# A change to a kernel

A Trainium2 kernel in raw Bass. Each change is traced through the code before it is run; then its result is given, and at the end why.

## The inputs

From the reference program:

~~~python
kernel_name = 'mk_gnn_resnorm_d1_gnn_r32_0fced4'
_drawn_inputs = setup_inputs
def setup_inputs(seed: int=0):
    np.random.seed(seed)
    _w = jnp.asarray
    def _rec_inputs():
        import jax
        import jax.numpy as jnp
        _gk = jax.random.key(seed)
        x = -6.415e-05 + 1 * jax.random.normal(jax.random.fold_in(_gk, 1), (625, 512), jnp.float32)
        _s = jax.random.randint(jax.random.fold_in(_gk, 2), (10000,), 0, 625, jnp.int32)
        _d = jax.random.randint(jax.random.fold_in(_gk, 3), (10000,), 0, 625, jnp.int32)
        _loop = jnp.arange(625, dtype=jnp.int32)
        src = jnp.concatenate([_s, _d, _loop])
        dst = jnp.concatenate([_d, _s, _loop])
        _o = jnp.argsort(dst, stable=True)
        src = src[_o]
        dst = dst[_o]
        edge_type_8 = jax.random.randint(jax.random.fold_in(_gk, 12), (20625,), 0, 8, jnp.int32)
        return (x, src, dst, edge_type_8)
    x, src, dst, edge_type_8 = _rec_inputs()
    def _L0_gnn_setup():
        import jax, jax.numpy as jnp
        import numpy as np
        N = 625
        E = 5000
        D = 512
        R = 8
        key = jax.random.key(seed)
        ks = jax.random.split(key, 8)
        inp = {'input': jax.random.normal(ks[0], (N, D), dtype=jnp.float32), 'heads': jax.random.randint(ks[1], (E,), 0, N), 'tails': jax.random.randint(ks[2], (E,), 0, N), 'rel': jax.random.randint(ks[3], (E,), 0, R), 'W_self': jax.random.normal(ks[4], (D, D), dtype=jnp.float32) * 0.03, 'b_self': jnp.zeros((D,), dtype=jnp.float32), 'W_rel': jax.random.normal(ks[5], (2 * R, D, D), dtype=jnp.float32) * 0.03, 'b_rel': jnp.zeros((2 * R, D), dtype=jnp.float32)}
        return inp
    _L0_gnn_all = _L0_gnn_setup()
    _L0_gnn_in = {k: v for k, v in _L0_gnn_all.items() if k in ('W_self', 'b_self', 'W_rel', 'b_rel')}
    del _L0_gnn_all
    return {'x': x, 'src': src, 'dst': dst, 'edge_type_8': edge_type_8, 'L0_gnn_W_self': _L0_gnn_in['W_self'], 'L0_gnn_b_self': _L0_gnn_in['b_self'], 'L0_gnn_W_rel': _L0_gnn_in['W_rel'], 'L0_gnn_b_rel': _L0_gnn_in['b_rel']}
def setup_inputs(seed=0):
    import zlib
    import numpy as np
    out = dict(_drawn_inputs(seed))
    spreads = {'L0_gnn_b_self': (0.0, 0.379), 'L0_gnn_b_rel': (0.0, 0.1)}
    factors = {}
    for name, (base, spread) in spreads.items():
        noise = np.random.default_rng([zlib.crc32(name.encode()), seed]).standard_normal(out[name].shape)
        drawn = base * np.exp(spread * noise) if base else spread * noise
        out[name] = jnp.asarray(drawn.astype(out[name].dtype))
    for name, factor in factors.items():
        out[name] = (out[name] * factor).astype(out[name].dtype)
    return out
~~~

## The kernel

This version passes the check below. Parts that the changes do not touch are left out, as marked.

~~~python
import concourse.bass as bass
from concourse import mybir
from contextlib import ExitStack
N = 625
D = 512
R = 8
E = 20625
P = 128
NB = (N + P - 1) // P
NP = NB * P
KD = D // P
LASTP = N - (NB - 1) * P
EP = 125
ET = E // EP
CH_T = 11
CHUNKS = 16
CH_E = CH_T * EP
CH_S = CH_E + CH_E % 2
CH_BUF = 8
CH_LAG = 2
SCANS = 4
SEED_LEAD = 3
SEEDS = 2 * NB - SEED_LEAD
NO_BUCKET = 200.0
TS = 3
TW = 210
HALVES = CAP_T = 2
CAP = CAP_T * P
BUCKETS = R * NB * TS
COLS = BUCKETS * HALVES
MAX_ROUNDS = (E + CAP - 1) // CAP
SINGLES = 2 * R
SLOTS = 10
G1 = 2
G2 = 4
RB = 3
BPP = 28
BATCHES = (G2 - G1) * BPP
ET_R = BATCHES * RB
RING_B = 7
B_MADE = [3, 3, 3, 3, 3, 3, 3, 3, 4, 0]
B_USED = [0, 3, 3, 3, 3, 3, 3, 3, 3, 4]
assert sum(B_MADE) == sum(B_USED) == BPP and G1 * CH_BUF == CHUNKS and CH_BUF + CH_LAG == 2 * NB
GPR = SINGLES * NB
UPR = R * NB
X_SCALE = 2.0
W_SCALE = 32.0
H_SCALE = X_SCALE * W_SCALE
EPS = 1e-5
# ... lines 50 to 52 left out
A_STEPS = [(kind, hb) for hb in range(NB) for kind in ("A01", "A2", "T")]
def build(nc, x, xt, src, dst, et, w_self, b_self, w, b, out):
    f32, f16, i32 = mybir.dt.float32, mybir.dt.float16, mybir.dt.int32
    ALU = mybir.AluOpType
    ACT = mybir.ActivationFunctionType
    AX = mybir.AxisListType
    ds = bass.ds
    key_row = nc.dram_tensor("key_row", (CHUNKS, EP, CH_T), f16, kind="Internal").ap()
    ctx = ExitStack()
    with ctx:
        def sb(name, shape, dt):
            return ctx.enter_context(nc.sbuf_tensor(name, shape, dt))
        def sem(name):
            return ctx.enter_context(nc.semaphore(name))
        Hb = sb("Hb", [P, SLOTS, NB, 2, D], f16)
        def slot_f32(s, parts=P):
            return Hb[0:parts, s, :, :, :].rearrange("p m h d -> p (m h d)").bitcast(f32)
        x_stage = slot_f32(6).rearrange("p (k n) -> p k n", k=KD)
# ... lines 71 to 76 left out
        kbuf = rank_raw[:, 0:CH_BUF * CH_S].rearrange("p (c e) -> p c e", c=CH_BUF)[:, :, 0:CH_E]
        AB = sb("AB", [P, 2, 2, NB * NP], f16)
        A = [AB[:, p, 0, :].rearrange("p (m n) -> p m n", m=NB) for p in range(2)]
        AT = [AB[:, p, 1, :].rearrange("p (m n) -> p m n", m=NB) for p in range(2)]
        AB_flat = AB[:, :, :, :].rearrange("p a b n -> p (a b n)")
        scan = AB_flat[0:BUCKETS, 0:2 * SCANS * CH_S].bitcast(f32).rearrange("p (c e) -> p c e", c=SCANS)[:, :, 0:CH_E]
        RT_W = 2 * P + COLS
        route = AB_flat[0:EP, 0:RING_B * RB * RT_W].rearrange("p (b t w) -> p b t w", b=RING_B, t=RB)
        XT = sb("XT", [P, KD, 2, NP], f16)
        wf = sb("wf", [P, 2, KD * D], f32)
        whl = sb("whl", [P, 2, 2, KD * D], f16)
        bias = sb("bias", [P, 2, D], f32)
# ... lines 89 to 95 left out
        si = sb("si", [EP, ET], i32)
        di = sb("di", [EP, ET], i32)
        ei = sb("ei", [EP, ET], i32)
# ... lines 99 to 113 left out
        ones = sb("ones", [P, 2], f16)
        zeros = sb("zeros", [P, P], f16)
        zero_f = sb("zero_f", [P, 1], f32)
        offset = sb("offset", [P, 1], f32)
        total = sb("total", [P, 1], f32)
        most = sb("most", [1, 1], f32)
        over = sb("over", [1, MAX_ROUNDS], f32)
        rounds_f = sb("rounds_f", [1, 1], f32)
        rounds_i = sb("rounds_i", [1, 1], i32)
        stats = sb("stats", [P, NB, 6], f32)
        mv = sb("mv", [P, NB, 2], f32)
        sd = sb("sd", [P, NB], f32)
        rstd = sb("rstd", [P, NB], f32)
        shift = sb("shift", [P, NB], f32)
        bank = [ctx.enter_context(nc.psum_tensor(f"bank{i}", [P, 512], f32)) for i in range(8)]
        b_rank, b_total, b_heads, b_tails = bank[6], bank[6][:, ET_R:ET_R + BUCKETS], bank[7], bank[5]
        b_h2, b_a = bank[5], bank[6]
        b_t = bank[7][:, 0:NP // 2].bitcast(f16).rearrange("p (m n) -> p m n", m=NB)
        edges_in = sem("edges_in")
        x_in = [sem(f"x_in{k}") for k in range(KD)]
        bself_in = sem("bself_in")
        w_in = [sem("w_in0"), sem("w_in1")]
        b_in = [sem("b_in0"), sem("b_in1")]
        key_out = sem("key_out")
        key_in = [sem(f"key_in{c}") for c in range(CH_BUF)]
        xn_in = sem("xn_in")
        out_done = sem("out_done")
        const_done = sem("const_done")
        const_step = sem("const_step")
        x_hi = sem("x_hi")
        x_lo = sem("x_lo")
        w_hi = sem("w_hi")
        w_lo = sem("w_lo")
        small = sem("small")
        key_done = sem("key_done")
        h_mm = sem("h_mm")
        h_seed = sem("h_seed")
        h_t = sem("h_t")
        h_hi = sem("h_hi")
        h_lo = sem("h_lo")
        mask_done = sem("mask_done")
        scan_done = sem("scan_done")
        m_done = sem("m_done")
        rank_mm = sem("rank_mm")
        total_done = sem("total_done")
# ... lines 159 to 182 left out
        def fin_at(rnd, m, n):
            return rnd * (6 * NB - 1) + (m * 6 + n)
        gates = sem("gates")
        block = ctx.enter_context(nc.Block())
        def gate(e):
            e.sem_inc(gates, 1)
        def rounds_loop(e):
            reg = e.alloc_register("rounds")
            e.reg_mov(reg, 1)
            return reg
        @block.sync
        def _(sp):
            for k in range(KD):
                sp.dma_start(x_stage[:, k, :], xt[:, k, :]).then_inc(x_in[k], 16)
                sp.dma_start(wf[:, 1, k * D:(k + 1) * D], w_self[:, k * D:(k + 1) * D]).then_inc(x_in[k], 16)
            sp.dma_start(wf[:, 0, :], w[0, :, :]).then_inc(w_in[0], 16)
            sp.dma_start(bself, b_self.to_broadcast([P, D])).then_inc(bself_in, 16)
            reg = rounds_loop(sp)
            def load_w(S, s, slot):
                sp.wait_ge(w_lo, KD * S)
                sp.dma_start(wf[:, slot, :], w[ds(s, 1), :, :].rearrange("a p n -> (a p) n"))\
                    .then_inc(w_in[slot], 16)
            with sp.Fori(0, reg) as rnd:
                with sp.Fori(0, G1) as it:
                    sp.wait_ge(key_out, 16)
                    sp.wait_ge(out_done, rnd * (16 * NB) + 1)
                    for c in range(CH_BUF):
                        sp.wait_ge(rank_mm, rnd * CHUNKS + it * CH_BUF + c + 1)
                        sp.dma_start(kbuf[:, c, :],
                                     key_row[ds(it * CH_BUF + c, 1), :, :]
                                     .rearrange("c p t -> c (p t)").to_broadcast([BUCKETS, CH_E]))\
                            .then_inc(key_in[c], 16)
                        if c == CH_BUF // 2 - 1:
                            load_w(rnd * SINGLES + it * 2 + 1, it * 2 + 1, 1)
                    load_w(rnd * SINGLES + it * 2 + 2, it * 2 + 2, 0)
                with sp.Fori(G1, R - 1) as it:
                    load_w(rnd * SINGLES + it * 2 + 1, it * 2 + 1, 1)
                    load_w(rnd * SINGLES + it * 2 + 2, it * 2 + 2, 0)
                load_w(rnd * SINGLES + SINGLES - 1, SINGLES - 1, 1)
                load_w(rnd * SINGLES + SINGLES, 0, 0)
                sp.wait_ge(h_mm, rnd * GPR + GPR + NB)
                sp.dma_start(xn[:, 0:NB - 1, :],
                             x[0:(NB - 1) * P, :].rearrange("(m p) d -> p m d", p=P)).then_inc(xn_in, 16)
                sp.dma_start(xn[0:LASTP, NB - 1, :], x[(NB - 1) * P:N, :]).then_inc(xn_in, 16)
                for m in range(NB):
                    sp.wait_ge(o_done, rnd * NB + m + 1)
                    rows = P if m < NB - 1 else LASTP
                    sp.dma_start(out[m * P:m * P + rows, :], o[0:rows, m, :]).then_inc(out_done, 16)
                sp.wait_ge(rounds_done, rnd + 1)
                gate(sp)
                sp.reg_load(reg, rounds_i[0:1, 0:1])
                sp.sem_inc(rounds_read, 1)
                sp.wait_ge(out_done, rnd * (16 * NB) + 16 * NB + 1)
                gate(sp)
        @block.gpsimd
        def _(pool):
            pool.sem_inc(h_lo, 2)
            pool.sem_inc(m_done, SCANS)
            pool.memset(zero_f[:, :], 0.0).then_inc(const_step, 1)
            pool.memset(key[:, CHUNKS - 1, :], NO_BUCKET).then_inc(pads, 1)
            for a in (head1, tail1):
                pool.memset(a[:, ET:ET_R], 0.0).then_inc(pads, 1)
            pool.sem_inc(out_done, 1)
            iota = nc.gpsimd.iota
            iota(iota0[:, :], [[1, 256]], base=0, channel_multiplier=0,
                 allow_small_or_imprecise_dtypes=True).then_inc(const_done, 1)
            iota(iota1[:, :], [[1, 256]], base=1, channel_multiplier=0,
                 allow_small_or_imprecise_dtypes=True).then_inc(const_done, 1)
            iota(bucket_id[:, :], [[1, 1]], base=0, channel_multiplier=1,
                 allow_small_or_imprecise_dtypes=True).then_inc(const_done, 1)
            iota(thresholds[:, :], [[CAP, MAX_ROUNDS]], base=0, channel_multiplier=0,
                 allow_small_or_imprecise_dtypes=True).then_inc(const_done, 1)
            pool.memset(ones[:, :], 1.0).then_inc(const_done, 1)
            pool.memset(zeros[:, :], 0.0).then_inc(const_done, 1)
            pool.memset(offset[:, :], 0.0).then_inc(const_done, 1)
            pool.memset(ident[:, :], 0.0).then_inc(const_step, 1)
            pool.memset(ident_f[:, :], 0.0).then_inc(const_step, 1)
            pool.wait_ge(const_step, 3)
            for m in (ident, ident_f):
                pool.affine_select(out=m[:, :], in_=m[:, :], compare_op=ALU.not_equal, fill=1.0, base=0,
                                   pattern=[[-1, P]], channel_multiplier=1).then_inc(const_done, 1)
            reg = rounds_loop(pool)
            def low(n, slot, gg, m):
                pool.wait_ge(h_hi, n + 1)
                nc.gpsimd.tensor_tensor(Hb[:, ds(slot, 1), m, 1, :].rearrange("p a d -> p (a d)"),
                                        t[:, gg % 2, :],
                                        Hb[:, ds(slot, 1), m, 0, :].rearrange("p a d -> p (a d)"),
                                        ALU.subtract).then_inc(h_lo, 1)
            with pool.Fori(0, reg) as rnd:
                with pool.Fori(0, G1) as it:
                    for gg in range(2 * NB):
                        if gg < CH_BUF:
                            pool.wait_ge(scan_done, rnd * (CHUNKS + 1) + it * CH_BUF + (gg + 2))
                            nc.gpsimd.tensor_tensor(kbuf[:, gg, :], scan[:, gg % SCANS, :], kbuf[:, gg, :],
                                                    ALU.mult).then_inc(m_done, 1)
                        if gg < SEED_LEAD:
                            low(rnd * GPR + it * (2 * NB) + gg, it * 2 + gg // NB, gg, gg % NB)
                    pool.wait_ge(h_t, rnd * GPR + it * (2 * NB) + 3 * NB)
                    pool.sem_inc(h_lo, SEEDS)
                with pool.Fori(G1, G2) as it:
                    B = 0
                    for gg in range(2 * NB):
                        for _ in range(B_MADE[gg]):
                            pool.wait_ge(route_oh, rnd * BATCHES + it * BPP + (B + 1 - G1 * BPP))
                            j = it * (BPP * RB) + (B * RB - G1 * BPP * RB)
                            nc.gpsimd.tensor_tensor(
                                route[:, B % RING_B, :, P:2 * P], place[:, B % RING_B, :, :],
                                tail1[:, ds(j, RB)].unsqueeze(2).to_broadcast([EP, RB, P]), ALU.mult)\
                                .then_inc(route_t, 1)
                            B += 1
                        low(rnd * GPR + it * (2 * NB) + gg, it * 2 + gg // NB, gg, gg % NB)
                for gg in range(2 * NB):
                    low(rnd * GPR + G2 * 2 * NB + gg, G2 * 2 + gg // NB, gg, gg % NB)
                with pool.Fori(0, R - SLOTS // 2) as g:
                    for gg in range(2 * NB):
                        low(rnd * GPR + g * (2 * NB) + SLOTS * NB + gg, g * 2 + gg // NB, gg, gg % NB)
                pool.wait_ge(rounds_done, rnd + 1)
                gate(pool)
                pool.reg_load(reg, rounds_i[0:1, 0:1])
                pool.sem_inc(rounds_read, 1)
        @block.scalar
        def _(act):
            act.sem_inc(a_ev, 1)
            act.sem_inc(acc_ev, 1)
            act.dma_start(si[:, :], src).then_inc(edges_in, 16)
            act.dma_start(di[:, :], dst).then_inc(edges_in, 16)
            act.dma_start(ei[:, :], et).then_inc(edges_in, 16)
            act.dma_start(bias[:, 0, :], b[0:1, :].to_broadcast([P, D])).then_inc(b_in[0], 16)
            act.wait_ge(const_step, 1)
            nc.scalar.activation(sd[:, 0:1], zero_f[:, :], ACT.Sqrt).then_inc(sd_first, 1)
            def split_w(slot, k):
                nc.scalar.activation(whl[:, slot, 0, k * D:(k + 1) * D], wf[:, slot, k * D:(k + 1) * D],
                                     ACT.Copy, scale=W_SCALE).then_inc(w_hi, 1)
            for k in range(KD):
                act.wait_ge(x_in[k], 32)
                nc.scalar.activation(XT[:, k, 0, :], x_stage[:, k, :], ACT.Copy, scale=X_SCALE)\
                    .then_inc(x_hi, 1)
                nc.scalar.activation(whl[:, 1, 0, k * D:(k + 1) * D], wf[:, 1, k * D:(k + 1) * D], ACT.Copy,
                                     scale=W_SCALE).then_inc(x_hi, 1)
                if k == 1:
                    act.wait_ge(key_done, 1)
                    act.dma_start(key_row.rearrange("c p t -> p c t"), key[:, :, :]).then_inc(key_out, 16)
            act.wait_ge(w_in[0], 16)
            for k in range(KD):
                split_w(0, k)
            reg = rounds_loop(act)
            def next_w(S, s, m, slot, k, bias_k=KD - 1):
                if k == 0:
                    act.wait_ge(w_in[slot], m * 16 + 16)
                    act.wait_ge(h_mm, NB * S)
                split_w(slot, k)
                if k == bias_k:
                    act.wait_ge(h_t, NB * S)
                    act.dma_start(bias[:, slot, :], b[ds(s, 1), :].to_broadcast([P, D]))\
                        .then_inc(b_in[slot], 16)
            def high(n, slot, gg, m):
                act.wait_ge(h_t, n + NB + 1)
                nc.scalar.activation(Hb[:, ds(slot, 1), m, 0, :].rearrange("p a d -> p (a d)"),
                                     t[:, gg % 2, :], ACT.Copy).then_inc(h_hi, 1)
            def w_turn(rnd, G, gg, bias_k=KD - 1):
                if gg < KD:
                    next_w(rnd * SINGLES + G * 2 + 1, G * 2 + 1, rnd * R + G, 1, gg, bias_k)
                if NB <= gg < NB + KD:
                    next_w(rnd * SINGLES + G * 2 + 2, (G * 2 + 2) % SINGLES, rnd * R + G + 1, 0, gg - NB)
            def unit_step(U, kind, hb, par):
                if kind == "A01":
                    act.wait_ge(a_mm, U * 2 + 4)
                    nc.scalar.activation(A[par][:, hb, 0:2 * TW], b_a[:, 0:2 * TW], ACT.Copy)\
                        .then_inc(a_ev, 1)
                if kind == "A2":
                    act.wait_ge(a_mm, U * 2 + 5)
                    nc.scalar.activation(A[par][:, hb, 2 * TW:3 * TW], b_a[:, 0:TW], ACT.Copy)\
                        .then_inc(a_ev, 1)
            with act.Fori(0, reg) as rnd:
                with act.Fori(0, G1) as G:
                    for gg in range(2 * NB):
                        n = rnd * GPR + G * (2 * NB) + gg
                        w_turn(rnd, G, gg, 0)
                        if gg < SEEDS:
                            to = gg + SEED_LEAD
                            if to % NB == 0 or gg == 0:
                                act.wait_ge(b_in[to // NB], (rnd * R + G) * 16 + 16)
                            act.wait_ge(h_t, n + (SEED_LEAD + 1))
                            nc.scalar.activation(bank[to % NB][:, :], bias[:, to // NB, :], ACT.Copy,
                                                 scale=H_SCALE).then_inc(h_seed, 1)
                        if gg < SEED_LEAD:
                            high(n, G * 2 + gg // NB, gg, gg % NB)
                        else:
                            act.wait_ge(h_mm, n + (NB + 1))
                            nc.scalar.activation(
                                Hb[:, ds(G * 2 + gg // NB, 1), gg % NB, 0, :].rearrange("p a d -> p (a d)"),
                                bank[gg % NB][:, :], ACT.Copy).then_inc(h_hi, 1)
                with act.Fori(G1, G2) as G:
                    B = 0
                    for gg in range(2 * NB):
                        w_turn(rnd, G, gg)
                        for _ in range(B_MADE[gg]):
                            act.wait_ge(route_oh, rnd * BATCHES + G * BPP + (B + 1 - G1 * BPP))
                            for i in range(RB):
                                j = G * (BPP * RB) + (B * RB + i - G1 * BPP * RB)
                                last = nc.scalar.activation(
                                    route[:, B % RING_B, i, 0:P], place[:, B % RING_B, i, :], ACT.Copy,
                                    scale=head1[:, ds(j, 1)])
                            last.then_inc(route_h, 1)
                            B += 1
                        high(rnd * GPR + G * (2 * NB) + gg, G * 2 + gg // NB, gg, gg % NB)
                G = G2
                for s in range(20):
# ... lines 391 to 396 left out
                    if s % 2:
                        high(rnd * GPR + G * 2 * NB + gg, G * 2 + gg // NB, gg, gg % NB)
                        if gg >= NB:
                            m = gg - NB
                            act.wait_ge(acc_ev, rnd * NB + 1)
                            nc.scalar.activation(bank[m][:, :], acc[:, m, :], ACT.Copy).then_inc(acc_in, 1)
                def relation(i, k, par, with_h):
                    for what, j in P2:
                        if what == "a":
                            kind, hb = A_STEPS[j]
                            unit_step(rnd * UPR + (i + 1) * NB + hb, kind, hb, 1 - par)
                        elif with_h:
                            gg = par * NB + j
                            w_turn(rnd, k + SLOTS // 2, gg)
                            high(rnd * GPR + k * (2 * NB) + SLOTS * NB + gg, k * 2 + par, gg, j)
# ... lines 412 to 420 left out
                def keep(m):
                    act.wait_ge(fin_step, fin_at(rnd, m, 1))
                    nc.scalar.activation(acc[:, m, :], bank[m][:, :], ACT.Copy).then_inc(acc_ev, 1)
                for m in range(NB):
                    rows = P if m < NB - 1 else LASTP
# ... lines 426 to 430 left out
                    if m < NB - 1:
                        act.wait_ge(fin_step, fin_at(rnd, m, 6))
                        nc.scalar.activation(o[0:rows, m, :], y[0:rows, m, :], ACT.Identity,
                                             bias=shift[0:rows, m:m + 1], scale=rstd[0:rows, m:m + 1])\
                            .then_inc(o_done, 1)
                keep(NB - 1)
                act.wait_ge(b_in[0], rnd * (16 * R) + 16 * R + 16)
                act.wait_ge(rounds_done, rnd + 1)
                gate(act)
                act.reg_load(reg, rounds_i[0:1, 0:1])
                act.sem_inc(rounds_read, 1)
        @block.vector
        def _(dve):
            v = nc.vector
            dve.sem_inc(t_ev, 1)
            dve.sem_inc(rounds_read, 1)
            steps = [0]
            def step(ins):
                steps[0] += 1
                ins.then_inc(small, 1)
                dve.wait_ge(small, steps[0])
            def x_part(k):
                dve.wait_ge(x_hi, 2 * k + 2)
                v.scalar_tensor_tensor(XT[:, k, 1, :], x_stage[:, k, :], X_SCALE, XT[:, k, 0, :],
                                       ALU.mult, ALU.subtract)
                v.scalar_tensor_tensor(whl[:, 1, 1, k * D:(k + 1) * D], wf[:, 1, k * D:(k + 1) * D], W_SCALE,
                                       whl[:, 1, 0, k * D:(k + 1) * D], ALU.mult, ALU.subtract)\
                    .then_inc(x_lo, 1)
            dve.wait_ge(edges_in, 48)
            dve.wait_ge(pads, 3)
            step(v.tensor_scalar(hb_f[:, :], si[:, :], float(P), None, ALU.is_ge))
            for i in range(2, NB):
                step(v.scalar_tensor_tensor(hb_f[:, :], si[:, :], float(P * i), hb_f[:, :], ALU.is_ge, ALU.add))
            x_part(0)
            step(v.tensor_scalar(ts_f[:, :], di[:, :], float(TW), None, ALU.is_ge))
            step(v.scalar_tensor_tensor(ts_f[:, :], di[:, :], float(2 * TW), ts_f[:, :], ALU.is_ge, ALU.add))
            step(v.scalar_tensor_tensor(tmp_f[:, :], ei[:, :], float(NB * TS), ts_f[:, :], ALU.mult, ALU.add))
            v.scalar_tensor_tensor(key[:, :, :].rearrange("p c t -> p (c t)")[:, 0:ET], hb_f[:, :], float(TS),
                                   tmp_f[:, :], ALU.mult, ALU.add).then_inc(key_done, 1)
            for k in range(1, KD):
                x_part(k)
            step(v.tensor_scalar(head1[:, 0:ET], si[:, :], 1.0, None, ALU.add))
            step(v.scalar_tensor_tensor(head1[:, 0:ET], hb_f[:, :], -float(P), head1[:, 0:ET], ALU.mult, ALU.add))
            step(v.tensor_scalar(tail1[:, 0:ET], di[:, :], 1.0, None, ALU.add))
            step(v.scalar_tensor_tensor(tail1[:, 0:ET], ts_f[:, :], -float(TW), tail1[:, 0:ET], ALU.mult, ALU.add))
            def split_w(n, slot, k):
                dve.wait_ge(w_hi, n * KD + (k + 1))
                v.scalar_tensor_tensor(whl[:, slot, 1, k * D:(k + 1) * D], wf[:, slot, k * D:(k + 1) * D],
                                       W_SCALE, whl[:, slot, 0, k * D:(k + 1) * D],
                                       ALU.mult, ALU.subtract).then_inc(w_lo, 1)
            dve.wait_ge(x_lo, KD)
            dve.sem_inc(w_lo, KD)
            for k in range(KD):
                split_w(0, 0, k)
            dve.wait_ge(bself_in, 16)
            for m in range(NB):
                dve.wait_ge(h_mm, m + 1)
                v.scalar_tensor_tensor(acc[:, m, :], bself, H_SCALE, bank[m][:, :], ALU.mult, ALU.add)\
                    .then_inc(h_t, 1)
            dve.wait_ge(const_done, 9)
            dve.wait_ge(key_done, 1)
            reg = rounds_loop(dve)
            def evacuate(rnd, G, gg, source, shift=0):
                n = rnd * GPR + G * (2 * NB) + (gg + shift)
                if gg % NB == 0:
                    m = rnd * R + G + shift // (2 * NB)
                    dve.wait_ge(b_in[gg // NB], m * 16 + 16)
                dve.wait_ge(h_mm, n + NB + 1)
                dve.wait_ge(h_lo, n + 1)
                v.scalar_tensor_tensor(t[:, gg % 2, :], bias[:, gg // NB % 2, :], H_SCALE, source[:, :],
                                       ALU.mult, ALU.add).then_inc(h_t, 1)
            def w_turn(rnd, G, gg):
                if gg < KD:
                    split_w(rnd * SINGLES + G * 2 + 1, 1, gg)
                if NB <= gg < NB + KD:
                    split_w(rnd * SINGLES + G * 2 + 2, 0, gg - NB)
            def mask_chunk(rnd, it, c):
                dve.wait_ge(key_in[c], rnd * (16 * G1) + it * 16 + 16)
                v.tensor_scalar(kbuf[:, c, :], kbuf[:, c, :], bucket_id[0:BUCKETS, :], None, ALU.is_equal)\
                    .then_inc(mask_done, 1)
            def count_chunk(rnd, it, c):
                C = rnd * CHUNKS + it * CH_BUF + c
                dve.wait_ge(mask_done, C + 1)
                dve.wait_ge(m_done, C + 1)
                dve.wait_ge(scan_done, C + rnd + 1)
                v.tensor_tensor_scan(scan[:, c % SCANS, :], kbuf[:, c, :],
                                     zero_f[0:BUCKETS, :].to_broadcast([BUCKETS, CH_E]),
                                     scan[:, (c - 1) % SCANS, CH_E - 1:CH_E], ALU.add, ALU.add)\
                    .then_inc(scan_done, 1)
            def one_hots(U, u_local, par):
                dve.wait_ge(a_mm, U * 2 + 1)
                T = TS * HALVES
                v.tensor_tensor(ohh[:, par, :, :], iota1[:, 0:P].unsqueeze(1).to_broadcast([P, T, P]),
                                edges[:, 0, ds(u_local * T, T)].unsqueeze(2).to_broadcast([P, T, P]),
                                ALU.is_equal)
                for j in range(T):
                    c = u_local * T + j
                    last = v.tensor_scalar(oht[:, par, j, :], iota1[:, 0:TW], edges[:, 1, ds(c, 1)], None,
                                           ALU.is_equal)
                last.then_inc(a_oh, 1)
            def transposes_out(U, hb, par):
                dve.wait_ge(t_mm, U + 1)
                v.tensor_copy(AT[par][:, :, hb * P:(hb + 1) * P], b_t).then_inc(t_ev, 1)
            with dve.Fori(0, reg) as rnd:
                v.tensor_copy(scan[:, SCANS - 1, CH_E - 1:CH_E], offset[0:BUCKETS, :]).then_inc(scan_done, 1)
                with dve.Fori(0, G1) as it:
                    mask_chunk(rnd, it, 0)
                    count_chunk(rnd, it, 0)
                    for gg in range(2 * NB):
# ... lines 540 to 546 left out
                        if gg >= SEED_LEAD:
                            n = rnd * GPR + it * (2 * NB) + gg
                            dve.wait_ge(h_hi, n + 1)
                            v.tensor_tensor(
                                Hb[:, ds(it * 2 + gg // NB, 1), gg % NB, 1, :].rearrange("p a d -> p (a d)"),
                                bank[gg % NB][:, :],
                                Hb[:, ds(it * 2 + gg // NB, 1), gg % NB, 0, :].rearrange("p a d -> p (a d)"),
                                ALU.subtract).then_inc(h_t, 1)
                dve.wait_ge(scan_done, rnd * (CHUNKS + 1) + CHUNKS + 1)
                v.tensor_tensor(total[0:BUCKETS, :], scan[:, SCANS - 1, CH_E - 1:CH_E], offset[0:BUCKETS, :],
                                ALU.subtract).then_inc(total_done, 1)
                dve.wait_ge(total_done, rnd + 1)
                v.tensor_scalar(offset[:, :], offset[:, :], -float(CAP), None, ALU.add).then_inc(round_step, 1)
                dve.wait_ge(rank_mm, rnd * CHUNKS + CHUNKS + CH_BUF)
                v.tensor_scalar(half[:, :], b_rank[0:EP, 0:ET_R], float(P + 1), None, ALU.is_ge)\
                    .then_inc(place_step, 1)
# ... lines 563 to 565 left out
                v.scalar_tensor_tensor(col[:, :], key[:, :, :].rearrange("p c t -> p (c t)")[:, 0:ET_R], float(HALVES),
                                       half[:, :], ALU.mult, ALU.add).then_inc(place_step, 1)
                dve.wait_ge(place_step, rnd * 3 + 3)
                gate(dve)
                with dve.Fori(G1, G2) as it:
                    B = 0
                    for gg in range(2 * NB):
                        for _ in range(B_MADE[gg]):
# ... lines 574 to 579 left out
                            for i in range(RB):
                                last = v.tensor_scalar(route[:, B % RING_B, i, 2 * P:RT_W],
                                                       iota0[0:EP, 0:COLS], col[:, ds(j + i, 1)], None,
                                                       ALU.is_equal)
                            last.then_inc(route_oh, 1)
                            B += 1
                        w_turn(rnd, it, gg)
# ... lines 587 to 595 left out
                G = G2
                U = rnd * UPR
# ... lines 598 to 638 left out
                def fin(m, n):
                    dve.wait_ge(fin_step, fin_at(rnd, m, n))
                def residual(m):
                    rows = P if m < NB - 1 else LASTP
                    dve.wait_ge(xs_done, rnd * NB + m + 1)
                    dve.wait_ge(out_mm, rnd * NB + m + 1)
                    v.scalar_tensor_tensor(y[0:rows, m, :], bank[m][0:rows, :], 0.0, xs[0:rows, m, :],
                                           ALU.max, ALU.add).then_inc(fin_step, 1)
                def statistics(m):
                    rows = P if m < NB - 1 else LASTP
                    fin(m, 1)
                    v.bn_stats(stats[0:rows, m, :], y[0:rows, m, :]).then_inc(fin_step, 1)
                    fin(m, 2)
                    gate(dve)
                    v.bn_aggr(mv[0:rows, m, :], stats[0:rows, m, :]).then_inc(fin_step, 1)
                    fin(m, 3)
                    v.tensor_scalar(mv[0:rows, m, 1:2], mv[0:rows, m, 1:2], EPS * H_SCALE ** 2, None, ALU.add)\
                        .then_inc(fin_step, 1)
                def normalise(m):
                    rows = P if m < NB - 1 else LASTP
                    dve.wait_ge(sd_first, 1)
                    dve.wait_ge(sd_done, rnd * NB + m + 1)
                    v.reciprocal(rstd[0:rows, m:m + 1], sd[0:rows, m:m + 1]).then_inc(fin_step, 1)
                    fin(m, 5)
                    if m < NB - 1:
                        v.scalar_tensor_tensor(shift[0:rows, m:m + 1], mv[0:rows, m, 0:1], -1.0,
                                               rstd[0:rows, m:m + 1], ALU.mult, ALU.mult).then_inc(fin_step, 1)
                    else:
                        v.tensor_scalar(o[0:rows, m, :], y[0:rows, m, :], mv[0:rows, m, 0:1],
                                        rstd[0:rows, m:m + 1], ALU.subtract, ALU.mult).then_inc(o_done, 1)
                for m in range(NB):
                    residual(m)
# ... lines 671 to 674 left out
                dve.wait_ge(round_step, rnd * 4 + 4)
        @block.tensor
        def _(pe):
            pe.sem_inc(rank_mm, CH_BUF)
            pe.sem_inc(route_mm, RING_B)
            pe.sem_inc(a_mm, 3)
            def h_products(dest, m, wslot, part=None, seeded=False):
                mm = []
                for k in range(KD):
                    for xh, wh in ((0, 0), (0, 1), (1, 0)):
                        mm.append((k, xh, wh))
                todo = mm if part is None else mm[part * 6:part * 6 + 6]
                for k, xh, wh in todo:
                    last = nc.tensor.matmul(dest[:, :], XT[:, k, xh, m * P:(m + 1) * P],
                                            whl[:, wslot, wh, k * D:(k + 1) * D],
                                            start=(k, xh, wh) == mm[0] and not seeded,
                                            stop=(k, xh, wh) == mm[-1], skip_group_check=seeded)
                if part != 0:
                    last.then_inc(h_mm, 1)
            for k in range(KD):
                pe.wait_ge(x_lo, k + 1)
                for m in range(NB):
                    for xh, wh in ((0, 0), (0, 1), (1, 0)):
                        last = nc.tensor.matmul(bank[m][:, :], XT[:, k, xh, m * P:(m + 1) * P],
                                                whl[:, 1, wh, k * D:(k + 1) * D],
                                                start=(k, xh, wh) == (0, 0, 0), stop=(k, xh, wh) == (KD - 1, 1, 0))
                    if k == KD - 1:
                        last.then_inc(h_mm, 1)
            pe.wait_ge(const_done, 9)
            reg = rounds_loop(pe)
            def group(n, S, gg, part=None, seed=None):
                if part != 1:
                    if gg % NB == 0:
                        pe.wait_ge(w_lo, S * KD + 2 * KD)
                    if seed is None:
                        pe.wait_ge(h_t, n + 1)
                    else:
                        pe.wait_ge(h_seed, seed)
                h_products(bank[gg % NB], gg % NB, gg // NB, part, seed is not None)
            def unit_step(U, kind, hb, par, up):
                if kind == "A01":
                    pe.wait_ge(a_oh, U + 1)
                    pe.wait_ge(a_ev, U * 2 + 1)
                    for j in range(2 * HALVES):
                        ts = j // HALVES
                        last = nc.tensor.matmul(b_a[:, ts * TW:(ts + 1) * TW], ohh[:, up, j, :], oht[:, up, j, :],
                                                start=j % HALVES == 0, stop=j % HALVES == HALVES - 1)
                    last.then_inc(a_mm, 1)
                if kind == "A2":
                    pe.wait_ge(a_ev, U * 2 + 2)
                    for j in range(2 * HALVES, 3 * HALVES):
                        last = nc.tensor.matmul(b_a[:, 0:TW], ohh[:, up, j, :], oht[:, up, j, :],
                                                start=j % HALVES == 0, stop=j % HALVES == HALVES - 1)
                    last.then_inc(a_mm, 1)
                if kind == "T":
                    pe.wait_ge(a_ev, U * 2 + 3)
                    pe.wait_ge(t_ev, U + 1)
                    for tb in range(NB):
                        last = nc.tensor.transpose(b_t[:, tb, :], A[par][:, hb, tb * P:(tb + 1) * P], ident[:, :])
                    last.then_inc(t_mm, 1)
            with pe.Fori(0, reg) as rnd:
                pe.wait_ge(acc_ev, rnd * NB + 1)
                gate(pe)
                with pe.Fori(0, G1) as it:
                    for gg in range(2 * NB):
# ... lines 740 to 743 left out
                        if c < 0:
                            continue
                        pe.wait_ge(m_done, rnd * CHUNKS + it * CH_BUF + (c + 1 + SCANS))
                        tiles = kbuf[:, c, :].rearrange("b (p t) -> b t p", t=CH_T)
                        for i in range(CH_T):
                            last = nc.tensor.matmul(b_rank[0:EP, ds(it * (CH_BUF * CH_T) + c * CH_T + i, 1)],
                                                    tiles[:, i, :], ones[0:BUCKETS, 0:1],
                                                    start=True, stop=True)
                        last.then_inc(rank_mm, 1)
                for dest in (b_heads, b_tails):
                    nc.tensor.matmul(dest[:, 0:COLS], zeros[:, :], whl[:, 0, 0, 0:COLS], start=True, stop=False,
                                     skip_group_check=True)
                with pe.Fori(G1, G2) as it:
                    B = 0
                    for gg in range(2 * NB):
                        group(rnd * GPR + it * (2 * NB) + gg, rnd * SINGLES + it * 2 + gg // NB, gg)
                        for _ in range(B_USED[gg]):
# ... lines 761 to 763 left out
                            for i in range(RB):
# ... lines 765 to 767 left out
                                last = nc.tensor.matmul(b_tails[:, 0:COLS], o_h[:, P:2 * P], o_h[:, 2 * P:RT_W],
                                                        start=False, stop=False, skip_group_check=True)
                            last.then_inc(route_mm, 1)
                            B += 1
                pe.wait_ge(place_step, rnd * 3 + 2)
                pe.wait_ge(total_done, rnd + 1)
                nc.tensor.matmul(b_total[0:1, :], total[0:BUCKETS, :], ident_f[0:BUCKETS, 0:BUCKETS],
                                 start=True, stop=True).then_inc(total_mm, 1)
                G = G2
                for s in range(20):
# ... lines 778 to 784 left out
                def relation(i, k, slot, par, build_next, with_h):
                    up = (1 + par) % 2
                    pe.wait_ge(h_lo, rnd * GPR + (i * 2 + 1) * NB + 2)
                    for s, (what, j) in enumerate(P2):
                        if s == 10:
                            pe.wait_ge(h_lo, rnd * GPR + (i * 2 + 2) * NB + 2)
                        d, nb = s // 10, s % 10 // 2
                        lhs = (AT, A)[d][par]
# ... lines 793 to 803 left out
                        if not build_next and s >= 10 and s % 2:
                            last.then_inc(out_mm, 1)
                        if what == "a" and build_next:
                            kind, hb = A_STEPS[j]
                            unit_step(rnd * UPR + (i + 1) * NB + hb, kind, hb, 1 - par, (up + hb) % 2)
                        if what == "h" and with_h:
                            if j == 0:
                                pe.wait_ge(w_lo, rnd * (SINGLES * KD) + k * (2 * KD) + (SLOTS + par + 2) * KD)
                            pe.wait_ge(h_t, rnd * GPR + k * (2 * NB) + (SLOTS * NB + par * NB + j + NB))
                            h_products(b_h2, j, par)
                with pe.Fori(0, 3) as k:
# ... lines 815 to 822 left out
def kernel(**inputs):
# ... lines 824 to 827 left out
    def tiles(a):
        return np.ascontiguousarray(np.asarray(a).reshape(EP, ET))
    def weights(a):
        a = np.asarray(a)
        a = np.swapaxes(a, -1, -2).reshape(*a.shape[:-2], KD, P, D)
        return np.ascontiguousarray(np.swapaxes(a, -2, -3).reshape(*a.shape[:-3], P, KD * D))
# ... lines 834 to 840 left out
        "src": tiles(inputs["src"]),
        "dst": tiles(inputs["dst"]),
        "et": tiles(inputs["edge_type_8"]),
# ... lines 844 to 850 left out
    args = [nc.dram_tensor(k, v.shape, mybir.dt.from_np(v.dtype), kind="ExternalInput").ap()
            for k, v in arrays.items()]
    out = nc.dram_tensor("out_dram", (N, D), mybir.dt.float32, kind="ExternalOutput").ap()
# ... lines 854 to 857 left out
~~~

## The check

Each version is built for the chip and then run in the instruction-level simulator with its race detector on. The run must end, and the outputs must be finite and agree with the reference within bounds. A version can fail by a data race, a semaphore race, a deadlock, NaN or inf, wrong values, a read of memory that it has not written, or a refusal by the build. The simulator fills memory that was never written with NaN and refuses most reads of bytes that still belong to an earlier tile.

## Change 1, to the kernel above

~~~diff
--- before.py
+++ after.py
@@ -21,6 +21,7 @@
 SCANS = 4
 SEED_LEAD = 3
 SEEDS = 2 * NB - SEED_LEAD
+WARM_UP = 40
 NO_BUCKET = 200.0
 TS = 3
 TW = 210
@@ -129,8 +130,10 @@
         b_rank, b_total, b_heads, b_tails = bank[6], bank[6][:, ET_R:ET_R + BUCKETS], bank[7], bank[5]
         b_h2, b_a = bank[5], bank[6]
         b_t = bank[7][:, 0:NP // 2].bitcast(f16).rearrange("p (m n) -> p m n", m=NB)
-        edges_in = sem("edges_in")
+        src_in = sem("src_in")
+        dst_in = sem("dst_in")
         x_in = [sem(f"x_in{k}") for k in range(KD)]
+        ws_in = [sem(f"ws_in{k}") for k in range(KD)]
         bself_in = sem("bself_in")
         w_in = [sem("w_in0"), sem("w_in1")]
         b_in = [sem("b_in0"), sem("b_in1")]
@@ -140,6 +143,7 @@
         out_done = sem("out_done")
         const_done = sem("const_done")
         const_step = sem("const_step")
+        zeros_done = sem("zeros_done")
         x_hi = sem("x_hi")
         x_lo = sem("x_lo")
         w_hi = sem("w_hi")
@@ -194,7 +198,7 @@
         def _(sp):
             for k in range(KD):
                 sp.dma_start(x_stage[:, k, :], xt[:, k, :]).then_inc(x_in[k], 16)
-                sp.dma_start(wf[:, 1, k * D:(k + 1) * D], w_self[:, k * D:(k + 1) * D]).then_inc(x_in[k], 16)
+                sp.dma_start(wf[:, 1, k * D:(k + 1) * D], w_self[:, k * D:(k + 1) * D]).then_inc(ws_in[k], 16)
             sp.dma_start(wf[:, 0, :], w[0, :, :]).then_inc(w_in[0], 16)
             sp.dma_start(bself, b_self.to_broadcast([P, D])).then_inc(bself_in, 16)
             reg = rounds_loop(sp)
@@ -253,7 +257,6 @@
             iota(thresholds[:, :], [[CAP, MAX_ROUNDS]], base=0, channel_multiplier=0,
                  allow_small_or_imprecise_dtypes=True).then_inc(const_done, 1)
             pool.memset(ones[:, :], 1.0).then_inc(const_done, 1)
-            pool.memset(zeros[:, :], 0.0).then_inc(const_done, 1)
             pool.memset(offset[:, :], 0.0).then_inc(const_done, 1)
             pool.memset(ident[:, :], 0.0).then_inc(const_step, 1)
             pool.memset(ident_f[:, :], 0.0).then_inc(const_step, 1)
@@ -270,13 +273,14 @@
                                         ALU.subtract).then_inc(h_lo, 1)
             with pool.Fori(0, reg) as rnd:
                 with pool.Fori(0, G1) as it:
-                    for gg in range(2 * NB):
-                        if gg < CH_BUF:
-                            pool.wait_ge(scan_done, rnd * (CHUNKS + 1) + it * CH_BUF + (gg + 2))
-                            nc.gpsimd.tensor_tensor(kbuf[:, gg, :], scan[:, gg % SCANS, :], kbuf[:, gg, :],
-                                                    ALU.mult).then_inc(m_done, 1)
-                        if gg < SEED_LEAD:
-                            low(rnd * GPR + it * (2 * NB) + gg, it * 2 + gg // NB, gg, gg % NB)
+                    for gg in range(CH_BUF):
+                        pool.wait_ge(scan_done, rnd * (CHUNKS + 1) + it * CH_BUF + (gg + 2))
+                        nc.gpsimd.tensor_tensor(kbuf[:, gg, :], scan[:, gg % SCANS, :], kbuf[:, gg, :],
+                                                ALU.mult).then_inc(m_done, 1)
+                        if gg == 1:
+                            low(rnd * GPR + it * (2 * NB), it * 2, 0, 0)
+                    for gg in range(1, SEED_LEAD):
+                        low(rnd * GPR + it * (2 * NB) + gg, it * 2, gg, gg)
                     pool.wait_ge(h_t, rnd * GPR + it * (2 * NB) + 3 * NB)
                     pool.sem_inc(h_lo, SEEDS)
                 with pool.Fori(G1, G2) as it:
@@ -304,24 +308,25 @@
         def _(act):
             act.sem_inc(a_ev, 1)
             act.sem_inc(acc_ev, 1)
-            act.dma_start(si[:, :], src).then_inc(edges_in, 16)
-            act.dma_start(di[:, :], dst).then_inc(edges_in, 16)
-            act.dma_start(ei[:, :], et).then_inc(edges_in, 16)
-            act.dma_start(bias[:, 0, :], b[0:1, :].to_broadcast([P, D])).then_inc(b_in[0], 16)
             act.wait_ge(const_step, 1)
             nc.scalar.activation(sd[:, 0:1], zero_f[:, :], ACT.Sqrt).then_inc(sd_first, 1)
+            act.dma_start(si[:, :], src).then_inc(src_in, 16)
+            act.dma_start(di[:, :], dst).then_inc(dst_in, 16)
+            act.dma_start(ei[:, :], et).then_inc(dst_in, 16)
             def split_w(slot, k):
                 nc.scalar.activation(whl[:, slot, 0, k * D:(k + 1) * D], wf[:, slot, k * D:(k + 1) * D],
                                      ACT.Copy, scale=W_SCALE).then_inc(w_hi, 1)
             for k in range(KD):
-                act.wait_ge(x_in[k], 32)
+                act.wait_ge(x_in[k], 16)
                 nc.scalar.activation(XT[:, k, 0, :], x_stage[:, k, :], ACT.Copy, scale=X_SCALE)\
                     .then_inc(x_hi, 1)
+                act.wait_ge(ws_in[k], 16)
                 nc.scalar.activation(whl[:, 1, 0, k * D:(k + 1) * D], wf[:, 1, k * D:(k + 1) * D], ACT.Copy,
                                      scale=W_SCALE).then_inc(x_hi, 1)
                 if k == 1:
                     act.wait_ge(key_done, 1)
                     act.dma_start(key_row.rearrange("c p t -> p c t"), key[:, :, :]).then_inc(key_out, 16)
+                    act.dma_start(bias[:, 0, :], b[0:1, :].to_broadcast([P, D])).then_inc(b_in[0], 16)
             act.wait_ge(w_in[0], 16)
             for k in range(KD):
                 split_w(0, k)
@@ -444,24 +449,27 @@
             v = nc.vector
             dve.sem_inc(t_ev, 1)
             dve.sem_inc(rounds_read, 1)
+            v.memset(zeros[:, :], 0.0).then_inc(zeros_done, 1)
             steps = [0]
             def step(ins):
                 steps[0] += 1
                 ins.then_inc(small, 1)
                 dve.wait_ge(small, steps[0])
             def x_part(k):
+                dve.wait_ge(x_hi, 2 * k + 1)
+                v.scalar_tensor_tensor(XT[:, k, 1, :], x_stage[:, k, :], X_SCALE, XT[:, k, 0, :],
+                                       ALU.mult, ALU.subtract).then_inc(x_lo, 1)
                 dve.wait_ge(x_hi, 2 * k + 2)
-                v.scalar_tensor_tensor(XT[:, k, 1, :], x_stage[:, k, :], X_SCALE, XT[:, k, 0, :],
-                                       ALU.mult, ALU.subtract)
                 v.scalar_tensor_tensor(whl[:, 1, 1, k * D:(k + 1) * D], wf[:, 1, k * D:(k + 1) * D], W_SCALE,
                                        whl[:, 1, 0, k * D:(k + 1) * D], ALU.mult, ALU.subtract)\
                     .then_inc(x_lo, 1)
-            dve.wait_ge(edges_in, 48)
+            x_part(0)
+            dve.wait_ge(src_in, 16)
             dve.wait_ge(pads, 3)
             step(v.tensor_scalar(hb_f[:, :], si[:, :], float(P), None, ALU.is_ge))
             for i in range(2, NB):
                 step(v.scalar_tensor_tensor(hb_f[:, :], si[:, :], float(P * i), hb_f[:, :], ALU.is_ge, ALU.add))
-            x_part(0)
+            dve.wait_ge(dst_in, 32)
             step(v.tensor_scalar(ts_f[:, :], di[:, :], float(TW), None, ALU.is_ge))
             step(v.scalar_tensor_tensor(ts_f[:, :], di[:, :], float(2 * TW), ts_f[:, :], ALU.is_ge, ALU.add))
             step(v.scalar_tensor_tensor(tmp_f[:, :], ei[:, :], float(NB * TS), ts_f[:, :], ALU.mult, ALU.add))
@@ -478,7 +486,7 @@
                 v.scalar_tensor_tensor(whl[:, slot, 1, k * D:(k + 1) * D], wf[:, slot, k * D:(k + 1) * D],
                                        W_SCALE, whl[:, slot, 0, k * D:(k + 1) * D],
                                        ALU.mult, ALU.subtract).then_inc(w_lo, 1)
-            dve.wait_ge(x_lo, KD)
+            dve.wait_ge(x_lo, 2 * KD)
             dve.sem_inc(w_lo, KD)
             for k in range(KD):
                 split_w(0, 0, k)
@@ -487,7 +495,7 @@
                 dve.wait_ge(h_mm, m + 1)
                 v.scalar_tensor_tensor(acc[:, m, :], bself, H_SCALE, bank[m][:, :], ALU.mult, ALU.add)\
                     .then_inc(h_t, 1)
-            dve.wait_ge(const_done, 9)
+            dve.wait_ge(const_done, 8)
             dve.wait_ge(key_done, 1)
             reg = rounds_loop(dve)
             def evacuate(rnd, G, gg, source, shift=0):
@@ -691,16 +699,26 @@
                                             stop=(k, xh, wh) == mm[-1], skip_group_check=seeded)
                 if part != 0:
                     last.then_inc(h_mm, 1)
-            for k in range(KD):
-                pe.wait_ge(x_lo, k + 1)
-                for m in range(NB):
-                    for xh, wh in ((0, 0), (0, 1), (1, 0)):
-                        last = nc.tensor.matmul(bank[m][:, :], XT[:, k, xh, m * P:(m + 1) * P],
-                                                whl[:, 1, wh, k * D:(k + 1) * D],
-                                                start=(k, xh, wh) == (0, 0, 0), stop=(k, xh, wh) == (KD - 1, 1, 0))
-                    if k == KD - 1:
-                        last.then_inc(h_mm, 1)
-            pe.wait_ge(const_done, 9)
+            pe.wait_ge(zeros_done, 1)
+            for _ in range(WARM_UP):
+                nc.tensor.matmul(b_rank[:, 0:P], zeros[:, :], zeros[:, :], start=True, stop=True)
+            for k in range(KD - 1):
+                for xh, wh in ((0, 0), (1, 0), (0, 1)):
+                    pe.wait_ge(x_hi, 2 * k + 2)
+                    pe.wait_ge(x_lo, 2 * k + xh + 2 * wh)
+                    for m in range(NB):
+                        nc.tensor.matmul(bank[m][:, :], XT[:, k, xh, m * P:(m + 1) * P],
+                                         whl[:, 1, wh, k * D:(k + 1) * D], start=(k, xh, wh) == (0, 0, 0),
+                                         stop=False)
+            k = KD - 1
+            pe.wait_ge(x_lo, 2 * KD)
+            for m in range(NB):
+                for xh, wh in ((0, 0), (0, 1), (1, 0)):
+                    last = nc.tensor.matmul(bank[m][:, :], XT[:, k, xh, m * P:(m + 1) * P],
+                                            whl[:, 1, wh, k * D:(k + 1) * D], start=False,
+                                            stop=(xh, wh) == (1, 0))
+                last.then_inc(h_mm, 1)
+            pe.wait_ge(const_done, 8)
             reg = rounds_loop(pe)
             def group(n, S, gg, part=None, seed=None):
                 if part != 1:
~~~

### Trace

1. Hunks in order.
- `WARM_UP = 40`: new constant.
- `edges_in` becomes `src_in` and `dst_in`; `ws_in[0..3]` and `zeros_done` are new.
- sp: the `w_self` DMAs into `wf[:, 1]` count on `ws_in[k]`.
- pool: the `zeros` memset on `const_done` is removed.
- pool G1 loop: the `kbuf` products stay; `low(0)` follows product 1, `low(1)` and `low(2)` follow product 7 (`h_hi`, `h_lo`, `m_done`).
- act: the edge DMAs follow the Sqrt; `x_in[k]` and `ws_in[k]` are waited at 16; the `bias[:, 0]` DMA moves to k == 1.
- dve: `zeros` memset; `x_part` increments `x_lo` twice and `x_part(0)` comes first; `x_lo` wait 2·KD; `const_done` 8.
- pe: 40 matmuls into `b_rank[:, 0:P]` (bank 6); prologue matmuls reordered with new waits; `const_done` 8.

2. DMA semaphores. `x_in[k]`, `ws_in[k]` and `src_in` each carry one DMA and are waited at 16. `dst_in` carries two and is waited at the full 32, before the first `di` read; `ei` is read later. `head1` and `tail1` read `si` and `di` after both waits. `b_in[0]` keeps one prologue DMA, and its loop wait `(rnd * R + G) * 16 + 16` is unchanged.

3. `const_done`: 4 iotas, `ones`, `offset` and 2 `affine_select` give 8, which matches both waits. `zeros` is read by pe after `pe.wait_ge(zeros_done, 1)`, which also precedes the `b_heads`/`b_tails` matmuls. The memset is an f16 SBUF write on VectorE, which is legal.

4. `x_hi` and `x_lo`. act gives `x_hi` = 2k+1 for `XT[:, k, 0]` and 2k+2 for `whl[:, 1, 0]`. dve gives `x_lo` = 2k+1 for `XT[:, k, 1]` and 2k+2 for `whl[:, 1, 1]`. The pe waits are:
- k=0, (0,0): `x_hi` ≥ 2, `x_lo` ≥ 0; only hi parts are read.
- k=0, (1,0): `x_lo` ≥ 1, the `XT` lo part.
- k=0, (0,1): `x_lo` ≥ 2, the `whl` lo part.
- k=2: `x_hi` ≥ 6, `x_lo` ≥ 4, 5, 6.
- k=3: `x_lo` ≥ 8, whose producer waited `x_hi` ≥ 8.

dve's reads of `x_stage` and `wf[:, 1]` are covered through act's DMA waits ahead of those increments. `dve.wait_ge(x_lo, 2 * KD)` still precedes the `w_lo` increment that frees `wf[:, 1]`. `start` is set once per bank 0..4, on the first matmul, and `h_mm` reaches 5 as before.

5. Prologue cycle? act k=0 needs only DMAs, so `x_part(0)` proceeds. The edge DMAs are issued before act's loop, after `const_step` ≥ 1, which pool's first memset meets. dve reaches `key_done` without needing `x_hi` > 2, so act's wait at k == 1 is met. No cycle forms.

6. Warm-up. The output is 128 fp32 columns of bank 6, in closed groups. The rank matmuls follow on the same engine, and the Trainium skill, "PSUM — Partial Sum Buffer", states that matmuls start and complete in program order. dve's read of `b_rank` waits on `rank_mm` = 24, attached to a later matmul, which orders it after the warm-up.

7. Pool order, as a deadlock question. With rnd = it = 0, the new order is mult0, mult1, low0, mult2..mult7, low1, low2.
- mult(gg) needs `scan_done` ≥ gg+2, which is dve's `count_chunk(gg)`.
- `count_chunk(c)` needs `m_done` ≥ c+1; with the initial 4, that is mult(c−4).
- `evacuate(gg)` needs `h_lo` ≥ n+1 with the initial 2. So gg = 0 and 1 are free, gg = 2 needs low0, and `h_lo` ≥ 3 is met after mult1.
- For gg ≥ 3, dve waits on `h_hi`, not `h_lo`, in the printed lines.
- low1 and low2 need `h_hi` ≥ 2 and 3, which come from act `high(1)` and `high(2)`, which need `h_t` ≥ 7 and 8.

For it = 1, `evacuate(0)` needs `h_lo` ≥ 11 and has 2+3+7 = 12. `evacuate(2)` needs 13, given by low0 of that trip. low0 needs `h_hi` ≥ 11, from `evacuate(0)`, and now stands behind mult1, which needs `count_chunk(1)`. A cycle would need dve to issue `evacuate(2)` before `count_chunk(1)`.

Lines 540 to 546 hold dve's placing of counts and evacuations, and are left out. The old order mult0, low0, mult1, low1, mult2, low2 already demanded count 1 before anything needing low1. Count 0 is printed ahead of the gg loop. The printed lines show no cycle.

8. Delayed low1 and low2: the buffer `t`. low1 reads `t[:, 1]` and low2 reads `t[:, 0]`. Who rewrites `t` before they run? Only `evacuate` writes `t` in the printed lines. In G1, act takes `high` from `t` only for gg < SEED_LEAD, so later groups bypass it.

The next writes are `evacuate(0)` and `evacuate(1)` of it = 1, with `h_lo` ≥ 11 and 12. `h_lo` passes 5 only by `pool.sem_inc(h_lo, SEEDS)`, issued after low1 and low2. The Trainium skill, "PSUM — Partial Sum Buffer", warns that a sequencer increment does not signal completion of earlier engine instructions. So the question is which increments can meet these waits.

9. `h_lo` at the trip end. In the old order, low2 was followed by mult3..mult7 and then `pool.wait_ge(h_t, ... + 3 * NB)`, i.e. `h_t` ≥ 15. Was low2's completion known there? `h_t` = 15 is dve's gg = 9 write. It follows `count_chunk(7)`, which waited `m_done` ≥ 8, the increment of mult3, issued after low2. That chain tied low1 and low2 to the wait, if count 7 precedes gg = 9 on dve, as CH_BUF = 8 < 10 groups suggests.

In the new order the chain is gone. low1 and low2 come after mult7, and nothing waits on their increments before `pool.sem_inc(h_lo, SEEDS)`. `h_t` ≥ 15 does not depend on them: it needs act's `h_hi` 10, `h_mm` and `h_seed`, none of which waits on `h_lo` ≥ 4 in the printed lines.

The values are `h_lo` = 3 after low0, with low1 and low2 in flight, and +7 giving 10.
- The wait ≥ 12 needs all ten increments, so the `t[:, 1]` write is safe.
- The wait ≥ 11 is met by 3+7+1, with low1 complete and low2 still in flight.
- `evacuate(0)` of it = 1 then writes `t[:, 0]`, which low2 reads.

In the old order ≥ 11 could only be met by the +7 (5 → 12). Now either the +7 or low1's increment can meet it, with low2 not yet counted. The same holds at the second trip's end for the wait ≥ 21.

10. Is that write held elsewhere? `evacuate` also waits on `b_in` and on `h_mm` ≥ 16, pe's group n = 10, which waits on `h_t` ≥ 11 and `w_lo`. Neither passes through pool after low2. dve's count 0 of it = 1 waits `m_done` ≥ 9, which is mult4, issued before low1. `key_in[0]` ≥ 32 hangs on `rank_mm` ≥ 9, chunk 0's rank matmul, which follows mult0 only. No printed line orders low2's read before the write.

11. Weighing. The counts, flags and constants close in steps 2 to 6, and no deadlock shows in step 7. The fault lies at `pool.sem_inc(h_lo, SEEDS)`, now unordered with low1's and low2's increments. The wait `h_lo` ≥ 11 can be met by different sets of increments, and the write to `t[:, 0]` against low2's read follows from it. The ambiguous wait comes before the write, so a semaphore race is forecast, with a data race on `t` second. A pass remains possible if the detector treats the increment as ordered behind pool's earlier instructions.

Verdict before the run: it fails with a semaphore race (chance of passing: 36 in 100).

### Result

The version failed with a data race.

~~~text
RaceCondition: Single-core race (core 0)
WRITE(t) without proper synchronization with prior op READ(t) which is Pool instruction #30, but this WRITE is only synchronized with Pool instructions through #29.
Prior Instruction I-401 :  PL TensorTensor out=[dt.float16@Hb_set:R[Pool_tmp_412][[51200, 128], [1, 512]]] in=[dt.float32@t_set:[[1024, 128], [1, 512]], dt.float16@Hb_set:R[Pool_tmp_406][[51200, 128], [1, 512]]] op=AluOpType.subtract  update:S[h_lo]++1
Current Instruction I-2910 : DVE TensorScalarPtr wait:S[h_lo]>=R[DVE_tmp_2907] out=[dt.float32@t_set:[[1024, 128], [1, 512]]] in=[dt.float32@bias_set:[[1024, 128], [1, 512]], 64, dt.float32@bank0_set:[[512, 128], [1, 512]]] op0=AluOpType.mult reverse0=False op1=AluOpType.add reverse1=False apply_transpose=False is_tensor_scalar_addr=False is_scalar_tensor_tensor=True is_tensor_tensor_scan=False negate_second_output=False  update:S[h_t]++1
~~~

## Trying a fix

Step 9 found it: the READ(t) is Pool's `low`, likely low2 as #30 with low1 as #29, and the DVE write is `evacuate(0)`. The repair must count low1 and low2 before `pool.sem_inc(h_lo, SEEDS)`, which serves both trips; a wait there keeps the new order.

~~~diff
--- before.py
+++ after.py
@@ -283,4 +283,5 @@
                         low(rnd * GPR + it * (2 * NB) + gg, it * 2, gg, gg)
                     pool.wait_ge(h_t, rnd * GPR + it * (2 * NB) + 3 * NB)
+                    pool.wait_ge(h_lo, rnd * GPR + it * (2 * NB) + SEED_LEAD + 2)
                     pool.sem_inc(h_lo, SEEDS)
                 with pool.Fori(G1, G2) as it:
~~~

At trip 0 the new wait asks 2 + 3 = 5, reached only when low2 is counted; the added 7 gives 12, so 11 cannot be met early. Trip 1 asks 15, and a round adds GPR = 80. Pool has already issued the three awaited increments, so no cycle forms. The remaining risk is a second fault in the reordered prologue or at left-out lines, hidden until now; it looks small. Chance of passing: 86 in 100.

The patched version passed the check.

The run confirms that the patched version has no reported race; it was not run on a chip. The patch cures the fault, and the moved `low(1)` and `low(2)` keep their new places. It gives up only the chance for Pool's sequencer to pass that point before `low(2)` completes. The one line covers both G1 trips. The call of `evacuate` in the G1 loop is not printed; the message shows a write to `t` from `bank0` behind a wait on `h_lo`, which fits `evacuate(0)`. No run tested the change's other hunks alone.

## Why change 1 failed

The Trainium skill, "PSUM — Partial Sum Buffer", gives the deciding rule: a sequencer semaphore operation waits only for dispatch of earlier engine instructions, not completion. Before the change, `low(2)` preceded product 3, whose `m_done` increment likely stood behind the `h_t` wait; dve's placing lines are left out.

By that rule a chip is exposed too: an early write would corrupt the low half of `Hb`, depending on timing (not run).

The trace in hindsight. Steps 8 to 10 reached the pair, `low(2)` reading `t[:, 0]` against `evacuate(0)` of it = 1. Their counts hold on recount (3+7+1 = 11; 12+1+7+1 = 21).

Step 11 went wrong in the kind of failure: "The ambiguous wait comes before the write, so a semaphore race is forecast, with a data race on `t` second." It took a wait that different sets of increments can meet for a semaphore race. That alone does not make one: here every set of increments that can meet the wait for 11 holds `low(1)`'s increment and the +7, and these two, on top of 3, meet it alone. Step 10 had already established the firmer fact: "No printed line orders low2's read before the write."

The printed code shows every `h_lo` increment issued by pool, with `low(2)` uncounted when the value is exactly 11. That pointed to an unordered read and write of named bytes, which is a data race. The run reported that race and no semaphore race, and the patched version, which changes only the point where the bulk amount is added, passes.

To carry over. When engine instructions that increment a semaphore stand ahead of a `sem_inc` on the same semaphore, with no wait for their completion between, compute which waits the bulk amount can meet while those instructions are in flight. If such a wait cannot be met without the bulk amount (here 3 + 1 + 1 is below 11) and is all that orders a write to bytes they still read, forecast the data race on those bytes.
